# A change to a kernel

A Trainium2 kernel in raw Bass. Each change is traced through the code before it is run; then its result is given, and at the end why.

## The inputs

From the reference program:

~~~python
kernel_name = 'mk_adj_ffn_d1_adj_r2_6eced2'
~~~

The reference program's inputs, by name, type and shape:

~~~text
x: float32 [2048, 512]
adj: float32 [2048, 2048]
L0_ffn_shared_w1: float32 [1024, 512]
L0_ffn_shared_w2: float32 [512, 1024]
L0_ffn_expert_w1: float32 [8, 1024, 512]
L0_ffn_expert_w2: float32 [8, 512, 1024]
L0_ffn_router_w: float32 [8, 512]
L0_ffn_ln_gamma: float32 [512]
L0_ffn_ln_beta: float32 [512]
~~~

## The kernel

This version passes the check below. Parts that the changes do not touch are left out, as marked.

~~~python
from contextlib import ExitStack
import concourse.bass as bass
from concourse import mybir
ALU = mybir.AluOpType
ACT = mybir.ActivationFunctionType
F32 = mybir.dt.float32
F16 = mybir.dt.float16
BF16 = mybir.dt.bfloat16
I32 = mybir.dt.int32
I16 = mybir.dt.int16
AX_X = mybir.AxisListType.X
ds = bass.ds
P = 128
N = 2048
D = 512
F = 1024
E = 8
UNITS = E + 1
NT = N // P
DB = D // P
FB = F // P
EPS = 1e-5
QMIN = 1e-5
Z_GROUPS = [(0, 8, (0, 1, 2, 3, 4, 5, 6, 7)), (8, 4, (0, 1, 2, 3)), (12, 4, (4, 5, 0, 1))]
Y_GROUPS = [(0, 6), (6, 6), (12, 4)]
G0_COLS = Z_GROUPS[0][1] * P
REST = N - G0_COLS
UNROLL = 4
A_SCALE = 256.0
U_SCALE = 16.0
# ... lines 31 to 41 left out
ROUTED_TILES = N // P + E - 1
TILES = NT + ROUTED_TILES
BASE_W = D + 1
RING = 6
AHEAD = RING - 1
PAD = N
ROUTE_TILE = 12
def build(nc, x, adj, adj_t, w1, w2, router_t, gamma, beta, out):
    with ExitStack() as ctx:
        def sb(name, shape, dt):
            return ctx.enter_context(nc.sbuf_tensor(name, shape, dt))
        def sem(name):
            return ctx.enter_context(nc.semaphore(name))
        x1_dram = nc.dram_tensor("x1_scratch", [N, D], F32, kind="Internal").ap()
        h_dram = nc.dram_tensor("h_scratch", [N + P, 2 * D], F16, kind="Internal").ap()
        base_dram = nc.dram_tensor("base_scratch", [N + P, BASE_W], F32, kind="Internal").ap()
# ... lines 58 to 62 left out
        HALF = REST // 2
# ... lines 64 to 66 left out
        a_in = region[:, o:o + 4 * 2 * N].bitcast(F32).rearrange("p (b n) -> p b n", b=4); o += 8 * N
        t_in = region[:, o:o + 2 * 2 * N].bitcast(F32).rearrange("p (b n) -> p b n", b=2)
# ... lines 69 to 71 left out
        xhat = zreg[:, :].bitcast(F32).rearrange("p (t d) -> p t d", t=NT)
# ... lines 73 to 80 left out
        hl_z = work[:, 0:4 * G0_COLS].rearrange("p (b h n) -> p b h n", b=2, h=2)
# ... lines 82 to 98 left out
        part = [work[:, 0:2 * HALF], work[:, 2 * HALF:4 * HALF], hb[:, 0, :], hb[:, 1, :]]
        part = [v.rearrange("p (h n) -> p h n", h=2) for v in part]
# ... lines 101 to 107 left out
        mv4 = sb("mv4", [P, UNROLL, 2], F32)
        r4 = sb("r4", [P, 4, UNROLL], F32)
# ... lines 110 to 113 left out
        power = sb("power", [P, UNROLL], F32)
# ... lines 115 to 163 left out
        before = sb("before", [P, E, E], F32)
        unit = sb("unit", [1, TILES], I32)
        bank = [ctx.enter_context(nc.psum_tensor(f"bank{i}", [P, 512], F32)) for i in range(8)]
        acc = [bank[i][:, :] for i in range(8)]
        pst = [bank[6][:, :].bitcast(F16), bank[7][:, :].bitcast(F16)]
        pst16 = [bank[6][:, :].bitcast(I16), bank[7][:, :].bitcast(I16)]
        ps_h = [[bank[4], bank[5]], [bank[0], bank[1]]]
        ps_y = [bank[2], bank[3]]
        ps_r = bank[7]
        ps_lg = [bank[7], bank[6]]
        CNT0, LIST0 = 64, 256
        ps_cnt = bank[7][:, CNT0:CNT0 + (NT + 1) * E].rearrange("p (t e) -> p t e", e=E)
        ps_list = bank[7][:, LIST0:LIST0 + ROUTED_TILES]
        x_in = [sem("x_in0"), sem("x_in1")]
        small_in = sem("small_in")
        a_loaded = [sem(f"a_loaded{i}") for i in range(4)]
        t_loaded = [sem(f"t_loaded{i}") for i in range(2)]
        consts = sem("consts")
        const0 = sem("const0")
        tri_ok = sem("tri_ok")
        xh_seq = sem("xh_seq")
        xab_ok = sem("xab_ok")
        nm_ok = sem("nm_ok")
        xv_ok = sem("xv_ok")
        xr_ok = sem("xr_ok")
        xc_ok = sem("xc_ok")
        xn_ok = sem("xn_ok")
# ... lines 191 to 196 stand in the diff
        deg_ok = sem("deg_ok")
        deg_root = sem("deg_root")
        dinv_ok = sem("dinv_ok")
        uhi_ok = sem("uhi_ok")
        ulo_ok = sem("ulo_ok")
        p1_step = sem("p1_step")
        parthi_ok = sem("parthi_ok")
        partlo_ok = sem("partlo_ok")
        rest_step = sem("rest_step")
        z_acc = sem("z_acc")
        zhi_ok = sem("zhi_ok")
        zlo_ok = sem("zlo_ok")
        at_loaded = [sem("at_loaded0"), sem("at_loaded1")]
        at_end_loaded = [sem(f"at_end_loaded{i}") for i in range(3)]
        athi_ok = sem("athi_ok")
        atlo_ok = sem("atlo_ok")
        p2_step = sem("p2_step")
        raw_loaded = [sem("raw_loaded0"), sem("raw_loaded1")]
        early_loaded = [sem(f"early_loaded{i}") for i in range(3)]
        abs_ok = sem("abs_ok")
        w_seq = sem("w_seq")
        tern_ok = sem("tern_ok")
        tr_ok = sem("tr_ok")
        turned = sem("turned")
# ... lines 221 to 271 left out
        adj_j = adj.rearrange("(j p) n -> j p n", p=P)
        adjt_j = adj_t.rearrange("(j p) n -> j p n", p=P)
        x_t = x.rearrange("(t p) d -> p t d", p=P)
# ... lines 275 to 277 left out
        XOPS = 2 * UNROLL
# ... lines 279 to 287 left out
        def early(rnd, s):
            if isinstance(rnd, int) and rnd < 2:
# ... lines 290 to 296 left out
                rnd += 1
            return early(rnd, q)
        def by_dma(q):
            return isinstance(q, int) and q < EARLY_CHUNKS and q % 2 == 1
        def turn_count(q):
            return q // 2 + 1 if isinstance(q, int) and q < EARLY_CHUNKS else q + 1 - EARLY_CHUNKS // 2
        def turn_bank(q, b):
            return q // 2 % 2 if isinstance(q, int) and q < EARLY_CHUNKS else b
        def later(g, m, s):
            q = EARLY_CHUNKS + STEPS * m + s
            if s == STEPS - 1:
                return q, 2, m
            if isinstance(m, int) and m == MIXED and s == STEPS - 2:
                return q, 2, EARLY0 - 1
            before = m <= MIXED if isinstance(m, int) else g == 0
            return q, 1, (2 * EARLY_W1 if before else 2 * EARLY_W1 - 1) + (STEPS - 1) * m + s
        block = ctx.enter_context(nc.Block())
        @block.sync
        def _(sp):
            def load_a(j, s, first):
                if not first:
                    sp.wait_ge(slo_ok, j - 3)
                sp.dma_start(a_in[:, s, :], adj_j[ds(j, 1), :, :].rearrange("a p n -> (a p) n")).then_inc(a_loaded[s], 16)
                if not (first and s < 2):
# ... lines 321 to 335 stand in the diff
                    if s == 0:
                        load_x(i + 1)
            for s in range(UNROLL):
                load_a(NT - UNROLL + s, s, False)
            sp.dma_start(gb[:, 0, :], gamma.rearrange("(a d) -> a d", a=1).to_broadcast([P, D])).then_inc(small_in, 16)
            sp.dma_start(gb[:, 1, :], beta.rearrange("(a d) -> a d", a=1).to_broadcast([P, D])).then_inc(small_in, 16)
            sp.dma_start(rt[:, :, :], router_t.rearrange("(b p) e -> p b e", p=P)).then_inc(small_in, 16)
            def turn(q):
                q, kind, c = early_at(q)
                dst = (w1t if kind == 1 else w2t)[:, ds(c * CHUNK, CHUNK)]
                sp.wait_ge(tern_ok, q + 1)
                sp.dma_start(dst.bitcast(I16).rearrange("p (k r) -> p k r", r=P), steps16[:, q % 2, :], transpose=True
                             ).then_inc(turned, 16)
            def load_early(rnd, s):
                q, kind, c = early(rnd, s)
                if q >= 3:
                    sp.wait_ge(tern_ok, q - 2)
                    if by_dma(q - 3):
                        turn(q - 3)
                if kind == 1:
                    sp.dma_start(raw_early[q % 3].rearrange("p (a d) -> p a d", a=2),
                                 w1_c[c, :, :, :]).then_inc(early_loaded[q % 3], 16)
                else:
                    sp.dma_start(raw_early[q % 3], w2_c[c, :, :]).then_inc(early_loaded[q % 3], 16)
            def load_w(chunk, b):
                q, kind, c = chunk
                sp.wait_ge(tern_ok, q - 1)
                if kind == 1:
# ... lines 364 to 371 left out
            def macro(g, m, first):
                c0, nc_ = Y_GROUPS[g][0] * P, Y_GROUPS[g][1] * P
                for s in range(STEPS):
# ... lines 375 to 377 left out
                    elif not (first and s < 2):
                        sp.wait_ge(atlo_ok, STEPS * m + s - 1)
                    sp.dma_start(at_end[:, j % 3, :] if g == 2 else at[:, s % 2, 0:nc_],
                                 adjt_j[ds(j, 1), :, c0:c0 + nc_].rearrange("a p n -> (a p) n")
                                 ).then_inc(at_end_loaded[j % 3] if g == 2 else at_loaded[s % 2], 16)
                    if isinstance(m, int) and m == 0 and s < 2:
                        turn(EARLY_CHUNKS - 3 + 2 * s)
                    if not (isinstance(m, int) and m == IDLE):
                        load_w(later(g, m - (g == 2), s), s % 2)
                if g == 0:
                    if first:
                        sp.wait_ge(z_acc, NT)
                    sp.dma_start(xg_r[:, ds(3 * m, 3), :], x_t[:, ds(3 * m, 3), :]).then_inc(xg_in, 16)
# ... lines 391 to 417 left out
            for b in range(2):
                sp.wait_ge(tern_ok, 2 * CHUNKS - 1 + b)
                sp.dma_start(raw[:, b, :].rearrange("p (t d) -> p t d", d=D), x_t[:, 12 + 2 * b:14 + 2 * b, :]
# ... lines 421 to 445 left out
            sp.dma_start(s2bc[:, 0, :], s2_dram[ds(u, 1), :].to_broadcast([P, D])).then_inc(s2_in[0], 16)
        @block.gpsimd
        def _(pool):
            def pool_wait(s, value):
                pool.wait_ge(s, value)
                pool.sem_inc(pool_waits, 1)
            nc.gpsimd.memset(ident[:], 0.0).then_inc(const0, 1)
            nc.gpsimd.memset(ident2[:], 0.0).then_inc(const0, 1)
            nc.gpsimd.memset(ones[:], 1.0).then_inc(const0, 1)
            nc.gpsimd.memset(before[:, :, :], 1.0).then_inc(const0, 1)
            nc.gpsimd.memset(s2[:, :], 0.0).then_inc(const0, 1)
            pool.wait_ge(const0, 5)
            nc.gpsimd.affine_select(out=ident[:], in_=ident[:], compare_op=ALU.not_equal, fill=1.0, base=0,
                                    pattern=[[-1, P]], channel_multiplier=1).then_inc(consts, 1)
            nc.gpsimd.affine_select(out=ident2[:], in_=ident2[:], compare_op=ALU.not_equal, fill=2.0,
                                    base=0, pattern=[[-1, P]], channel_multiplier=1).then_inc(consts, 1)
            nc.gpsimd.affine_select(out=tri[:], in_=ones[:], compare_op=ALU.is_gt, fill=0.0, base=0,
                                    pattern=[[1, P]], channel_multiplier=-1).then_inc(consts, 1)
            nc.gpsimd.memset(unit[:, 0:NT], 0).then_inc(consts, 1)
            nc.gpsimd.memset(power[:, :], -0.5).then_inc(consts, 1)
            nc.gpsimd.affine_select(out=before[:, :, :], in_=before[:, :, :], compare_op=ALU.is_gt, fill=0.0, base=0,
                                    pattern=[[1, E], [-1, E]], channel_multiplier=0).then_inc(consts, 1)
            nc.gpsimd.iota(first_of[:, :], pattern=[[-1, E]], base=E, channel_multiplier=0,
# ... lines 469 to 476 stand in the diff
            def add_identity(j):
                i, s = divmod(j, UNROLL)
                if j < Z_GROUPS[0][1]:
                    pool.wait_ge(sum_ok, j + 1)
                    square = a_in[:, s, j * P:(j + 1) * P]
                else:
                    pool.wait_ge(rest_ok, j + 1)
# ... lines 484 to 492 stand in the diff
                    add_identity(UNROLL * i + s + 1)
                x_root(i + 1)
            for s in range(UNROLL - 1):
                degree_root(NT - UNROLL + s + 1, (s + 1) % 2)
                add_identity(NT - UNROLL + s + 1)
            def norm_pair(t, alone=False, pair=None):
                pair = t // 2 if pair is None else pair
                pool.wait_ge(ln_var, pair + 1)
                nc.gpsimd.tensor_tensor(rb[:, :, 1], rb[:, :, 0], power[:, 0:2], ALU.pow).then_inc(ln_root, 1)
                for b in range(2):
                    if alone:
                        pool.wait_ge(h_ok, t + b + 1)
                        pool.wait_ge(h_stored[b], slot_count(t + b, b))
                        nc.gpsimd.tensor_copy(hb[:, b, 0:D], xb[:, b, :]).then_inc(hhi_ok, 1)
                    pool.wait_ge(hhi_ok, t + b + 1)
                    nc.gpsimd.tensor_tensor(hb[:, b, D:2 * D], xb[:, b, :], hb[:, b, 0:D],
                                            ALU.subtract).then_inc(hlo_ok, 1)
                for b in range(2):
                    pool_wait(hlo_ok, t + b + 1)
                    pool.dma_start(h_dram[ds((t + b) * P, P), :], hb[:, b, :]).then_inc(h_stored[b], 16)
            pool.wait_ge(small_in, 48)
            with pool.Fori(0, Y_GROUPS[2][0] // 2) as i:
                norm_pair(2 * i, pair=i)
# ... lines 516 to 522 left out
            pool.dma_start(h_dram[N:N + P, :], zero_row[:, 0:D].bitcast(F16)).then_inc(pads_stored, 16)
            pool.dma_start(base_dram[N:N + P, :], zero_row).then_inc(pads_stored, 16)
# ... lines 525 to 543 left out
            def scatter(n):
                pool_wait(y_ok, n + 1)
                pool.indirect_dma_start(out=out, out_offset=tokens(n), in_=o_t[:, n % 2, :], in_offset=None,
                                        bounds_check=N - 1, oob_is_err=False).then_inc(out_stored[n % 2], 16)
            for n in range(NT, NT + SLOTS):
                gather_h(n)
            pool.wait_ge(gate_stored, 16)
            for b in range(2):
                pool_wait(y_stored[b], 16 * NT // 2)
            for b in range(2):
                gather_base(NT + b)
            gather_h(NT + SLOTS)
            for n in range(NT, TILES):
                if n + SLOTS + 1 < TILES:
                    gather_h(n + SLOTS + 1)
                scatter(n)
                if n + 2 < TILES:
                    gather_base(n + 2)
            for b in range(2):
                pool.wait_ge(out_stored[b], 16 * ((ROUTED_TILES + 1 - b) // 2))
        @block.scalar
        def _(act):
            def high_s(j, b, first):
                act.wait_ge(sum_ok, j + 1)
                if j < Z_GROUPS[0][1]:
                    act.wait_ge(diag_ok, j + 1)
                if not first:
                    act.wait_ge(p1_step, j - 1)
                    act.wait_ge(slo_ok, j - 1)
                nc.scalar.activation(hl_z[:, b % 2, 0, :], a_in[:, b, 0:G0_COLS], ACT.Copy, scale=A_SCALE).then_inc(shi_ok, 1)
# ... lines 574 to 580 stand in the diff
                nc.scalar.activation(u_hi[:, ds(j * D, D)], xj, ACT.Copy, scale=dinv[:, ds(j, 1)]).then_inc(uhi_ok, 1)
            def x_moment(batch, k):
                s = k % UNROLL
                n = 2 * UNROLL * (batch - 1) + k
                if k == 0:
                    act.wait_ge(x_in[1], 16 * batch)
                if not (isinstance(batch, int) and batch == 1 and k == 0):
                    act.wait_ge(xab_ok, n)
                xt = xhat[:, ds(UNROLL * batch + s, 1), :].rearrange("p a d -> p (a d)")
# ... lines 590 to 600 stand in the diff
                        for k in BEFORE.get(s, ()):
                            x_moment(i + 1, k)
# ... lines 603 to 609 stand in the diff
            def part_high(k):
                if k < 2:
                    act.wait_ge(rest_ok, NT)
                    act.wait_ge(diag_ok, NT)
                    act.wait_ge(p1_step, NT - 1)
                elif k >= 4:
                    act.wait_ge(rest_step, k - 3 - (k - 3 >= NT))
                    if k - 3 == NT:
                        act.wait_ge(z_acc, Z_GROUPS[2][0])
                nc.scalar.activation(part[k % 4][:, 0, :], kept[:, k // NT, k % NT, :], ACT.Copy,
                                     scale=A_SCALE).then_inc(parthi_ok, 1)
            def z_high(g):
                t0, count, banks = Z_GROUPS[g]
                for k in range(count):
                    act.wait_ge(z_acc, t0 + k + 1)
                    nc.scalar.activation(z_hi[:, t0 + k, :], acc[banks[k]], ACT.Copy,
                                         scale=dinvz[:, t0 + k:t0 + k + 1]).then_inc(zhi_ok, 1)
            def sums(chunk, b, src, first=False):
                q, kind, c = chunk
                if not first:
                    act.wait_ge(tern_ok, q - 1)
                for a in range(2):
                    if not (isinstance(q, int) and q == 0 and a == 0):
                        act.wait_ge(abs_ok, 2 * q + a)
# ... lines 634 to 667 left out
            def high(g, J, b, first=False):
# ... lines 669 to 675 left out
                else:
                    act.wait_ge(at_loaded[b], 8 * (J - b) + 16)
                    if not first:
                        act.wait_ge(p2_step, J - 1)
                nc.scalar.activation(dst, src, ACT.Copy, scale=A_SCALE).then_inc(athi_ok, 1)
            def macro(g, m, first, norm_t=None, x1_from=None):
                high_step = 0 if g < 2 or x1_from is not None else 1
                for s in range(STEPS):
                    b = s % 2
                    if not (first and s < 2) and (s != 1 or x1_from is None):
                        high(g, STEPS * m + s, b)
                    past = g == 2 and not (isinstance(m, int) and m == IDLE)
                    mm = m - past
                    if s >= LAG:
                        if not (isinstance(m, int) and m == IDLE):
                            store_w(later(g, mm, s - LAG), (s - LAG) % 2)
                    elif first and s:
                        store_w(early(ROUNDS - 1, s - LAG + early_count(ROUNDS - 1)), (s - LAG) % 2)
                    elif not (first or isinstance(m, int) and m == IDLE + 1):
                        store_w(later(g, mm - 1, s - LAG + STEPS), (s - LAG) % 2)
                    if not (isinstance(m, int) and m == IDLE):
# ... lines 697 to 704 left out
            def h_high(t, b):
                act.wait_ge(h_ok, t + 1)
                if not (isinstance(t, int) and t < 2):
# ... lines 708 to 715 left out
            def store_s2(part, c0, c1, base):
                act.wait_ge(s2t_ok, part + 1)
                for k in range(4):
                    act.dma_start(s2_rows[k, c0:c1, :], s2t[32 * k + c0 - base:32 * k + c1 - base, :]
                                  ).then_inc(s2_stored[part], 16)
# ... lines 721 to 743 left out
            nc.scalar.activation(junk[:, 0:1], power[:, 0:1], ACT.Silu)
            store_x1(2, xg_z)
            def tile(n, b, lead):
                for half in range(2):
                    act.wait_ge(pre_ok, 2 * n + half + 1)
                    if lead >= 1:
                        act.wait_ge(h1lo_ok, 2 * n + half - 1)
                    cols = slice(half * 512, half * 512 + 512)
# ... lines 752 to 757 left out
                    act.wait_ge(h1_ok, 2 * n + half + 1)
                    nc.scalar.activation(h1hl[:, b, 0, cols], h1[:, cols], ACT.Copy, scale=U_SCALE).then_inc(h1hi_ok, 1)
# ... lines 760 to 762 left out
            def store_gate():
                act.wait_ge(gate_ok, 1)
                act.dma_start(base_dram[0:N, D:D + 1].rearrange("(t p) a -> p (t a)", p=P), gate,
# ... lines 766 to 770 left out
            def shared_tile(n, r):
                tile(n, r % 2, min(n, 2) if isinstance(n, int) else 2)
                if not (isinstance(n, int) and n < 2):
                    next_base(n, r % 2)
                if not (isinstance(n, int) and n == 0):
# ... lines 776 to 780 left out
                for b in range(2):
                    shared_tile(2 * i + b, b)
            act.wait_ge(l_ok, NT + 1)
            nc.scalar.activation(ex[:, :, :], lg[:, :, :], ACT.Exp).then_inc(e_ok, 1)
            for n in range(ROUTE_TILE, NT):
                shared_tile(n, n % 2)
                if n == ROUTE_TILE:
                    store_gate()
            tile(NT, 0, 2)
            shared_store(NT - 1, 1)
            tile(NT + 1, 1, 2)
            with act.Fori(NT // 2 + 1, TILES // 2) as i:
                for b in range(2):
                    tile(2 * i + b, b, 2)
            tile(TILES - 1, 0, 2)
        @block.vector
        def _(dve):
            def chained(ins, s, value):
                ins.then_inc(s, 1)
                dve.wait_ge(s, value)
            dve.wait_ge(consts, 7)
            def x_stats(batch, s):
                t = UNROLL * batch + s
                chained(nc.vector.bn_stats(st4[:, s, :], xhat[:, ds(t, 1), :].rearrange("p a d -> p (a d)")),
# ... lines 805 to 835 stand in the diff
                                               in1=halves(t_in[:, b, G0_COLS:N]), op0=ALU.mult, op1=ALU.add,
                                               accum_out=rs[:, b, 1:2]).then_inc(rest_ok, 1)
                deg, safe = dv[:, b, 1:2], dv[:, b, 2:3]
                dve.wait_ge(sum_ok, j + 1)
                dve.wait_ge(rest_ok, j + 1)
                chained(nc.vector.tensor_scalar(deg, rs[:, b, 0:1], rs[:, b, 1:2], 0.5, ALU.add, ALU.mult), deg_seq, j + 1)
                nc.vector.tensor_scalar(safe, deg, 1.0, 1e-30, ALU.add, ALU.max).then_inc(deg_ok, 1)
            def dinv_of(j, b):
                deg, root = dv[:, b, 1:2], dv[:, b, 3:4]
# ... lines 845 to 887 stand in the diff
            dve.wait_ge(dinv_ok, NT)
            nc.vector.tensor_scalar(dinvz[:, :], dinv[:, :], 0.5 / A_SCALE, None, ALU.mult).then_inc(dinvz_ok, 1)
            def part_low(k):
                dve.wait_ge(parthi_ok, k + 1)
                nc.vector.scalar_tensor_tensor(out=part[k % 4][:, 1, :], in0=kept[:, k // NT, k % NT, :],
                                               scalar=A_SCALE, in1=part[k % 4][:, 0, :], op0=ALU.mult,
                                               op1=ALU.subtract).then_inc(partlo_ok, 1)
            def z_low(g):
                t0, count, banks = Z_GROUPS[g]
                for k in range(count):
                    dve.wait_ge(zhi_ok, t0 + k + 1)
                    nc.vector.scalar_tensor_tensor(out=z_lo[:, t0 + k, :], in0=acc[banks[k]],
                                                   scalar=dinvz[:, t0 + k:t0 + k + 1], in1=z_hi[:, t0 + k, :],
                                                   op0=ALU.mult, op1=ALU.subtract).then_inc(zlo_ok, 1)
            def ternary(chunk, b, src, first=False):
                q, kind, c = chunk
                base, n = WOPS * q, 0
                dve.wait_ge(abs_ok, 2 * q + 2)
                if kind == 1:
                    k, width, scale, total = 2, D, s1[:, ds(2 * c, 2)], asum[:, b, 0:2]
                else:
                    k, width, scale, total = 1, F, s2[:, ds(c, 1)], thr[:, b, 1, 1:2]
                    nc.vector.tensor_scalar(total, asum[:, b, 0:1], asum[:, b, 1:2], None, ALU.add).then_inc(w_seq, 1)
                    n += 1
                    dve.wait_ge(w_seq, base + n)
                nc.vector.tensor_scalar(scale, total, 1.0 / width, QMIN, ALU.mult, ALU.max)
                nc.vector.tensor_scalar(thr[:, b, 0, 0:k], total, 1.0 / width, QMIN, ALU.mult, ALU.max).then_inc(w_seq, 1)
# ... lines 915 to 919 left out
                if not first:
# ... lines 921 to 924 left out
                for a in range(k):
                    cols = slice(a * width, (a + 1) * width)
# ... lines 927 to 930 left out
                    ins = nc.vector.tensor_scalar(words, rows, thr[:, b, 0, a:a + 1], None, ALU.mult)
# ... lines 932 to 952 left out
            def turn_s2(part, done):
                dve.wait_ge(tern_ok, done)
                if part:
                    dve.wait_ge(s2_stored[part - 1], 64)
                nc.vector.transpose(s2t[:, :], s2[:, S2_FROM[part]:S2_FROM[part] + 32]).then_inc(s2t_ok, 1)
            def norm_parts(part, t, pair=None):
                pair = t // 2 if pair is None else pair
                if isinstance(t, int) and t >= 12:
# ... lines 961 to 963 left out
                if part == 0:
# ... lines 965 to 972 left out
                    nc.vector.tensor_scalar(rb[:, :, 0], mvb[:, :, 1], 1.0 + EPS, EPS * EPS, ALU.mult,
                                            ALU.add).then_inc(ln_var, 1)
                    return
                dve.wait_ge(ln_root, pair + 1)
                for b in range(2):
                    nc.vector.scalar_tensor_tensor(out=xb[:, b, :], in0=x1[b], scalar=mvb[:, b, 0:1], in1=gb[:, 0, :],
                                                   op0=ALU.subtract, op1=ALU.mult).then_inc(ln_normed, 1)
                for b in range(2):
                    dve.wait_ge(ln_normed, t + b + 1)
                    nc.vector.scalar_tensor_tensor(out=xb[:, b, :], in0=xb[:, b, :], scalar=rb[:, b, 1:2],
                                                   in1=gb[:, 1, :], op0=ALU.mult, op1=ALU.add).then_inc(h_ok, 1)
            def low(g, J, b):
# ... lines 985 to 989 left out
                nc.vector.scalar_tensor_tensor(out=dst[:, 1, :], in0=src, scalar=A_SCALE, in1=dst[:, 0, :],
                                               op0=ALU.mult, op1=ALU.subtract).then_inc(atlo_ok, 1)
            NORM_STEPS = {0: (), 1: (0, 2), 2: (0, 2)}
            def macro(g, m, norm_t=None, x1_from=None, norm_pair=None):
                for s in range(STEPS):
                    b = s % 2
                    if not (isinstance(m, int) and m == 0 and s < 2) and (s != 1 or x1_from is None):
# ... lines 997 to 1000 left out
                    if not (isinstance(m, int) and m == IDLE):
# ... lines 1002 to 1004 left out
            def x1_of_group(g, xg):
# ... lines 1006 to 1010 left out
                for k in range(count):
                    if g == 2 and k % 2 == 0:
                        dve.wait_ge(xz_in[k // 2], 16)
                    nc.vector.scalar_tensor_tensor(out=xg[:, k, :], in0=acc[k], scalar=1.0 / (A_SCALE * U_SCALE),
                                                   in1=x_rows[:, k, :], op0=ALU.mult, op1=ALU.add).then_inc(x1_ok, 1)
            r_n = [0]
            def rstep(ins):
                r_n[0] += 1
                chained(ins, r_seq, r_n[0])
# ... lines 1020 to 1043 left out
            def tile(n, b, shared, lead, u, between=()):
                for half in range(2):
                    dve.wait_ge(m1_ok, n + 1)
                    if lead >= 1:
                        dve.wait_ge(h1_ok, 2 * n + half - 1)
                    nc.vector.tensor_tensor(
                        pre[:, half * 512:(half + 1) * 512].rearrange("p (f t) -> p f t", f=4),
                        ps_h[b][half][:, :].rearrange("p (f t) -> p f t", f=4),
                        s1[:, ds(u * FB + half * 4, 4)].rearrange("p (f a) -> p f a", a=1).to_broadcast([P, 4, P]),
                        ALU.mult).then_inc(pre_ok, 1)
                for work_, *args in between:
                    work_(*args)
                for half in range(2):
                    dve.wait_ge(h1hi_ok, 2 * n + half + 1)
                    cols = slice(half * 512, half * 512 + 512)
                    nc.vector.scalar_tensor_tensor(out=h1hl[:, b, 1, cols], in0=h1[:, cols], scalar=U_SCALE,
                                                   in1=h1hl[:, b, 0, cols], op0=ALU.mult,
                                                   op1=ALU.subtract).then_inc(h1lo_ok, 1)
            def route(n, r=None):
# ... lines 1063 to 1065 left out
                chained(nc.vector.tensor_reduce(row(lg), lgs[:, 0:3 * E].rearrange("p (a e) -> p e a", e=E),
                                                AX_X, ALU.add), l_seq, LO * n + 1)
                chained(nc.vector.tensor_reduce(mx[:, ds(n, 1)], row(lg), AX_X, ALU.max), l_seq, LO * n + 2)
                nc.vector.scalar_tensor_tensor(out=row(key), in0=row(lg), scalar=mx[:, ds(n, 1)], in1=first_of[:, :],
                                               op0=ALU.is_equal, op1=ALU.mult).then_inc(l_ok, 1)
            def output(n, b, shared, lead):
# ... lines 1072 to 1082 left out
                chained(nc.vector.scalar_tensor_tensor(out=scaled, in0=ps_y[b][:, :], scalar=1.0 / U_SCALE, in1=scale,
                                                       op0=ALU.mult, op1=ALU.mult), y_seq, n + 1)
                if shared:
                    nc.vector.tensor_tensor(base_t[:, b, 0:D], base_t[:, b, 0:D], scaled, ALU.add).then_inc(y_ok, 1)
                else:
                    nc.vector.scalar_tensor_tensor(out=o_t[:, b, :], in0=scaled, scalar=base_t[:, b, D:D + 1],
                                                   in1=base_t[:, b, 0:D], op0=ALU.mult, op1=ALU.add).then_inc(y_ok, 1)
            def shared_tile(n, r, routes=(), between=()):
                lead = min(n, 2) if isinstance(n, int) else 2
                tile(n, r % 2, True, lead, 0, between)
                if not (isinstance(n, int) and n == 0):
                    output(n - 1, (r + 1) % 2, True, min(n - 1, 2) if isinstance(n, int) else 2)
                for t in routes:
                    route(t, None if isinstance(t, int) else r + AHEAD)
# ... lines 1097 to 1109 left out
            def rs_(ins):
                q[0] += 1
                chained(ins, rt_seq, q[0])
# ... lines 1113 to 1121 left out
            rs_(nc.vector.tensor_scalar(til[:, 0, :], ps_cnt[:, NT, :], float(P - 1), None, ALU.add))
# ... lines 1123 to 1125 left out
            rs_(nc.vector.tensor_tensor(ahead_of, til[:, 1:2, :].to_broadcast([P, E, E]), before[:, :, :], ALU.mult))
            rs_(nc.vector.tensor_reduce(til[:, 2, :], ahead_of, AX_X, ALU.add))
            rs_(nc.vector.tensor_scalar(til[:, 0, :], til[:, 2, :], float(P), None, ALU.mult))
            rs_(nc.vector.tensor_tensor(sel[:, :, :], ps_cnt[:, 0:NT, :], til[:, 0:1, :].to_broadcast([P, NT, E]),
                                        ALU.add))
            rs_(nc.vector.tensor_tensor(sel[:, :, :], sel[:, :, :], hot16[:, 0:NT, :], ALU.mult))
            rs_(nc.vector.tensor_reduce(top, sel[:, :, :], AX_X, ALU.add))
# ... lines 1133 to 1145 left out
            nc.vector.tensor_tensor(tile_tok, tile_tok, column(tok_pad, ROUTED_TILES), ALU.mult).then_inc(slots_ok, 1)
            dve.wait_ge(e_ok, 1)
            rs_(nc.vector.tensor_reduce(se, ex[:, :, :], AX_X, ALU.add))
# ... lines 1149 to 1152 left out
            rs_(nc.vector.tensor_reduce(tacc, past, AX_X, ALU.add))
            nc.vector.tensor_copy(unit[:, NT:TILES], tacc).then_inc(unit_ok, 1)
            def list_of_tokens():
                dve.wait_ge(list_ok, 1)
                nc.vector.tensor_scalar(lst, ps_list, float(PAD), None, ALU.add).then_inc(lst_ok, 1)
# ... lines 1158 to 1180 left out
        def _(pe):
# ... lines 1182 to 1185 left out
            def block_j(j, s, start, last_one=False):
                pe.wait_ge(ulo_ok, j + 1)
                for k in range(Z_GROUPS[0][1]):
                    c = slice(k * P, (k + 1) * P)
                    last = parts(acc[k], hl_z[:, s % 2, 0, c], hl_z[:, s % 2, 1, c], u_hi[:, ds(j * D, D)],
                                 u_lo[:, ds(j * D, D)], start)
                    if last_one:
                        last.then_inc(z_acc, 1)
                if not last_one:
                    last.then_inc(p1_step, 1)
            pe.wait_ge(consts, 7)
            def turn_w(chunk, b, first):
# ... lines 1198 to 1202 left out
                if not isinstance(q, int) or q >= EARLY_CHUNKS:
# ... lines 1204 to 1206 left out
                for k in range(8):
                    dst = (k % 4) * 2 + k // 4 if kind == 1 else k
                    last = nc.tensor.transpose(pst[bank_][:, dst * P:(dst + 1) * P], tern[:, b, k * P:(k + 1) * P], ident[:, :])
                last.then_inc(tr_ok, 1)
# ... lines 1211 to 1214 left out
            def early_round(g, rnd, first):
                t0, count, banks = Z_GROUPS[g]
                opening, closing = rnd == 2 * (g - 1), rnd == 2 * g - 1
                for k8 in range(ROUND_STEPS):
                    j = ROUND_STEPS * (rnd - 2 * (g - 1)) + k8
                    pe.wait_ge(partlo_ok, ROUND_STEPS * rnd + k8 + 1)
                    opens, closes = opening and k8 == 0, closing and k8 == ROUND_STEPS - 1
                    for k in range(count):
                        if opens:
                            pe.wait_ge(zlo_ok, EVICTED[g][k])
                        s_jk = [part[k8 % 4][:, h, k * P:(k + 1) * P] for h in range(2)]
                        last = parts(acc[banks[k]], *s_jk, u_hi[:, ds(j * D, D)], u_lo[:, ds(j * D, D)], opens)
                        if closes:
                            last.then_inc(z_acc, 1)
                    if not closes:
                        last.then_inc(rest_step, 1)
                    if k8 < (EARLY if g == 1 else EARLY + EARLY_W1) and not (first and k8 == 0):
# ... lines 1232 to 1237 left out
                        turn_w(chunk, (k8 - 1) % 2, first and k8 <= 2)
# ... lines 1239 to 1243 left out
            def macro(g, m, first):
                t0, count = Y_GROUPS[g]
                for s in range(STEPS):
                    b = s % 2
                    late_turn = first and g == 1 and s == 1
                    idle = isinstance(m, int) and m == IDLE
                    if s and not (late_turn or idle):
                        turn_w(later(g, m - (g == 2), s - 1), (s - 1) % 2, False)
                    elif s == 0 and isinstance(m, int) and m == 0:
                        turn_w(early(ROUNDS - 1, early_count(ROUNDS - 1) - 1), 1, False)
                    elif s == 0 and not (isinstance(m, int) and m == IDLE + 1):
# ... lines 1255 to 1259 left out
                    opens = first and s == 0 and g == 0
                    for k in (2, 3, 4, 5, 0, 1) if opens else range(count):
                        if opens:
                            pe.wait_ge(zlo_ok, Z_LAST[k])
                        if first and s == 0 and g:
                            pe.wait_ge(x1_ok, Y_GROUPS[g - 1][0] + k + 1)
                        c = slice(k * P, (k + 1) * P)
                        s_jk = [(hl_end[:, j % 3, h, c] if g == 2 else hl[:, b, h, c]) for h in range(2)]
                        last = parts(acc[k], *s_jk, zj_hi, zj_lo, first and s == 0)
                    last.then_inc(p2_step, 1)
# ... lines 1270 to 1281 left out
            def first_product(n, u):
# ... lines 1283 to 1286 left out
                for f in range(FB):
                    for d in range(DB):
                        w = w1t[:, ds(u * (4 * CHUNK) + (f // 2) * CHUNK + d * 2 * P + (f % 2) * P, P)]
                        for h in range(2):
                            c = (h * DB + d) * P
                            last = nc.tensor.matmul(ps_h[b][f // 4][:, (f % 4) * P:(f % 4 + 1) * P], w,
                                                    ht[n % RING][:, c:c + P], start=(f % 4 == 0 and d == 0 and h == 0),
                                                    stop=False, skip_group_check=True)
                last.then_inc(m1_ok, 1)
            def logits(n):
# ... lines 1297 to 1300 left out
                for d in range(DB):
                    for h in range(2):
                        c = (h * DB + d) * P
                        last = nc.tensor.matmul(lgs[:, 0:3 * E], ht[n % RING][:, c:c + P],
                                                r3[:, d, :, :].rearrange("p a e -> p (a e)"),
                                                start=(d == 0 and h == 0), stop=False, skip_group_check=True)
                last.then_inc(r_ok, 1)
            def second_product(n, u, ahead=None):
# ... lines 1309 to 1312 left out
                for f in range(FB):
# ... lines 1314 to 1316 left out
                    for h in range(2):
                        last = nc.tensor.matmul(ps_y[b][:, :].rearrange("p (d c) -> p d c", d=DB),
                                                h1hl[:, b, h, f * P:(f + 1) * P], w,
                                                start=(f == 0 and h == 0), stop=False, skip_group_check=True)
                last.then_inc(m2_ok, 1)
# ... lines 1322 to 1351 left out
            for t in range(1, NT + 1):
                last = nc.tensor.matmul(ps_r[:, CNT0 + t * E:CNT0 + (NT + 1) * E], ones[:, :],
                                        hot_all[:, 0:(NT + 1 - t) * E], start=False, stop=t == NT, skip_group_check=True)
            last.then_inc(cnt_ok, 1)
# ... lines 1356 to 1359 left out
            for t in range(NT):
                last = nc.tensor.matmul(ps_list, lane_hot[:, :, t], tile_tok[:, t, :], start=t == 0, stop=t == NT - 1,
                                        skip_group_check=True)
            last.then_inc(list_ok, 1)
# ... lines 1364 to 1374 left out
def kernel(x, adj, L0_ffn_shared_w1, L0_ffn_shared_w2, L0_ffn_expert_w1, L0_ffn_expert_w2, L0_ffn_router_w,
# ... lines 1376 to 1392 left out
    out = nc.dram_tensor("out", (N, D), F32, kind="ExternalOutput").ap()
# ... lines 1394 to 1396 left out
~~~

## The check

Each version is built for the chip and then run in the instruction-level simulator with its race detector on. The run must end, and the outputs must be finite and agree with the reference within bounds. A version can fail by a data race, a semaphore race, a deadlock, NaN or inf, wrong values, a read of memory that it has not written, or a refusal by the build. The simulator fills memory that was never written with NaN and refuses most reads of bytes that still belong to an earlier tile. The race detector takes semaphore waits and drains, with what follows from them, as order. Queue order serves between TensorE's matmuls and transposes, except in the row-tile case below; on another engine it does not order a compute instruction's write after an earlier compute instruction's read, whatever the distance. It also counts as data races, when nothing orders them, two engines on one PSUM bank and 32-partition quadrant, reads included; two matmuls from different row tiles of one tiling mode into one bank and quadrant; and two Pool instructions in which different Q7 cores both read or both write the same 16 partitions, the cores being counted from each operand's start partition. A wait on an engine's compute instruction covers its earlier compute instructions. Most reads of SBUF or PSUM bytes last written under another tensor's name are refused, padding included.

## Change 1, to the kernel above

~~~diff
--- before.py
+++ after.py
@@ -191,6 +191,9 @@
         sum_ok = sem("sum_ok")
         rest_ok = sem("rest_ok")
         diag_ok = sem("diag_ok")
+        first_half = sem("first_half")
+        first_rest = sem("first_rest")
+        x_rest = sem("x_rest")
         shi_ok = sem("shi_ok")
         slo_ok = sem("slo_ok")
         deg_seq = sem("deg_seq")
@@ -321,15 +324,19 @@
                     sp.wait_ge(rest_ok, j - 1)
                 sp.dma_start(t_in[:, s % 2, :], adjt_j[ds(j, 1), :, :].rearrange("a p n -> (a p) n")
                              ).then_inc(t_loaded[s % 2], 16)
-            load_a(0, 0, True)
-            sp.dma_start(xhat[:, 0:UNROLL, :], x_t[:, 0:UNROLL, :]).then_inc(x_in[0], 16)
+            for c in (slice(0, G0_COLS), slice(G0_COLS, N)):
+                half = first_half if c.start == 0 else first_rest
+                sp.dma_start(a_in[:, 0, c], adj_j[0, :, c]).then_inc(half, 16)
+                sp.dma_start(t_in[:, 0, c], adjt_j[0, :, c]).then_inc(half, 16)
+            sp.dma_start(xhat[:, 0:1, :], x_t[:, 0:1, :]).then_inc(x_in[0], 16)
             def load_x(batch):
                 sp.dma_start(xhat[:, ds(UNROLL * batch, UNROLL), :], x_t[:, ds(UNROLL * batch, UNROLL), :]
                              ).then_inc(x_in[1], 16)
             load_a(1, 1, True)
+            sp.dma_start(xhat[:, 1:UNROLL, :], x_t[:, 1:UNROLL, :]).then_inc(x_rest, 16)
+            load_a(2, 2, True)
             load_x(1)
-            for s in range(2, UNROLL):
-                load_a(s, s, True)
+            load_a(3, 3, True)
             with sp.Fori(1, NT // UNROLL - 1) as i:
                 for s in range(UNROLL):
                     load_a(UNROLL * i + s, s, False)
@@ -469,8 +476,11 @@
                            allow_small_or_imprecise_dtypes=True).then_inc(consts, 1)
             pool.wait_ge(consts, 7)
             def x_root(batch):
-                pool.wait_ge(xv_ok, batch + 1)
+                pool.wait_ge(xv_ok, batch + 2)
                 nc.gpsimd.tensor_tensor(r4[:, 1, :], r4[:, 0, :], power[:, :], ALU.pow).then_inc(xr_ok, 1)
+            def x_first_root(part, c):
+                pool.wait_ge(xv_ok, part + 1)
+                nc.gpsimd.tensor_tensor(r4[:, 1, c], r4[:, 0, c], power[:, c], ALU.pow).then_inc(xr_ok, 1)
             def degree_root(j, b):
                 pool.wait_ge(deg_ok, j + 1)
                 nc.gpsimd.tensor_tensor(dv[:, b, 3:4], dv[:, b, 2:3], power[:, 0:1], ALU.pow).then_inc(deg_root, 1)
@@ -484,9 +494,10 @@
                     g, c = divmod(j * P - G0_COLS, REST // 2)
                     square = kept[:, g, j, c:c + P]
                 nc.gpsimd.tensor_tensor(square, square, ident2[:, :], ALU.add).then_inc(diag_ok, 1)
+            add_identity(0)
             degree_root(0, 0)
-            add_identity(0)
-            x_root(0)
+            x_first_root(0, slice(0, 1))
+            x_first_root(1, slice(1, UNROLL))
             for i in range(NT // UNROLL - 1):
                 for s in range(UNROLL):
                     degree_root(UNROLL * i + s + 1, (s + 1) % 2)
@@ -574,7 +585,7 @@
             def high_u(i, s):
                 j = UNROLL * i + s
                 xj = xhat[:, ds(j, 1), :].rearrange("p a d -> p (a d)")
-                act.wait_ge(xc_ok, i + 1)
+                act.wait_ge(xc_ok, 1 if j == 0 else i + 2)
                 nc.scalar.activation(xj, xj, ACT.Identity, bias=r4[:, 3, s:s + 1], scale=r4[:, 2, s:s + 1]).then_inc(xn_ok, 1)
                 act.wait_ge(dinv_ok, j + 1)
                 act.wait_ge(xn_ok, j + 1)
@@ -590,11 +601,12 @@
                 if k < UNROLL:
                     nc.scalar.activation(junk[:, :], xt, ACT.Copy, accum_out=xsum[:, 0, s:s + 1]).then_inc(xab_ok, 1)
                 else:
-                    act.wait_ge(nm_ok, batch + 1)
+                    act.wait_ge(nm_ok, batch + 2)
                     nc.scalar.activation(junk[:, :], xt, ACT.Square, bias=mv4[:, s, 0:1],
                                          accum_out=xsum[:, 1, s:s + 1]).then_inc(xab_ok, 1)
             BEFORE = {3: (6, 7)}
             AFTER = {0: (0, 1, 2), 1: (3,), 2: (4, 5)}
+            AFTER_FIRST = {1: (0, 1), 2: (2, 3, 4, 5)}
             def stream_round(i, last):
                 for s in range(UNROLL):
                     if not last:
@@ -603,7 +615,7 @@
                     high_s(UNROLL * i + s, s, isinstance(i, int) and i == 0 and s < 2)
                     high_u(i, s)
                     if not last:
-                        for k in AFTER.get(s, ()):
+                        for k in (AFTER if i else AFTER_FIRST).get(s, ()):
                             x_moment(i + 1, k)
             for i in range(NT // UNROLL):
                 stream_round(i, i == NT // UNROLL - 1)
@@ -805,31 +817,41 @@
                         xh_seq, XOPS * batch + 2 * s + 1)
                 dve.sem_inc(dve_waits, 1)
                 nc.vector.bn_aggr(mv4[:, s, :], st4[:, s, :]).then_inc(xh_seq, 1)
-            def x_first():
-                dve.wait_ge(xh_seq, XOPS)
-                nc.vector.tensor_scalar(r4[:, 0, :], mv4[:, :, 1], EPS, None, ALU.add).then_inc(xv_ok, 1)
-                chained(nc.vector.tensor_scalar(mv4[:, :, 0], mv4[:, :, 0], -1.0, None, ALU.mult), nm_ok, 1)
+            def x_first(part, c):
+                dve.wait_ge(xh_seq, 2 * c.stop)
+                nc.vector.tensor_scalar(r4[:, 0, c], mv4[:, c, 1], EPS, None, ALU.add).then_inc(xv_ok, 1)
+                chained(nc.vector.tensor_scalar(mv4[:, c, 0], mv4[:, c, 0], -1.0, None, ALU.mult), nm_ok, part + 1)
+            def x_first_scales(part, c):
+                dve.wait_ge(xr_ok, part + 1)
+                nc.vector.tensor_scalar(r4[:, 2, c], r4[:, 1, c], U_SCALE, None, ALU.mult)
+                nc.vector.scalar_tensor_tensor(out=r4[:, 3, c], in0=mv4[:, c, 0], scalar=U_SCALE, in1=r4[:, 1, c],
+                                               op0=ALU.mult, op1=ALU.mult).then_inc(xc_ok, 1)
             def x_mean(batch):
                 dve.wait_ge(xab_ok, 2 * UNROLL * batch - UNROLL)
                 nc.vector.tensor_scalar(mv4[:, :, 0], xsum[:, 0, :], -1.0 / D, None, ALU.mult).then_inc(nm_ok, 1)
             def x_var(batch):
                 dve.wait_ge(xab_ok, 2 * UNROLL * batch)
                 nc.vector.tensor_scalar(r4[:, 0, :], xsum[:, 1, :], 1.0 / D, EPS, ALU.mult, ALU.add).then_inc(xv_ok, 1)
-            def x_scales(batch, first):
-                dve.wait_ge(xr_ok, batch + 1)
-                if not first:
-                    dve.wait_ge(nm_ok, batch + 1)
-                    dve.wait_ge(xn_ok, UNROLL * batch)
+            def x_scales(batch):
+                dve.wait_ge(xr_ok, batch + 2)
+                dve.wait_ge(nm_ok, batch + 2)
+                dve.wait_ge(xn_ok, UNROLL * batch)
                 nc.vector.tensor_scalar(r4[:, 2, :], r4[:, 1, :], U_SCALE, None, ALU.mult)
                 nc.vector.scalar_tensor_tensor(out=r4[:, 3, :], in0=mv4[:, :, 0], scalar=U_SCALE, in1=r4[:, 1, :],
                                                op0=ALU.mult, op1=ALU.mult).then_inc(xc_ok, 1)
             def sums_of(j, s):
                 b = s % 2
-                dve.wait_ge(a_loaded[s], 4 * (j - s) + 16)
-                dve.wait_ge(t_loaded[b], 8 * (j - b) + 16)
+                opening = isinstance(j, int) and j == 0
+                if opening:
+                    dve.wait_ge(first_half, 32)
+                else:
+                    dve.wait_ge(a_loaded[s], 4 * (j - s) + (16 if s else 0))
+                    dve.wait_ge(t_loaded[b], 8 * (j - b) + (16 if b else 0))
                 nc.vector.scalar_tensor_tensor(out=a_in[:, s, 0:G0_COLS], in0=a_in[:, s, 0:G0_COLS], scalar=1.0,
                                                in1=t_in[:, b, 0:G0_COLS], op0=ALU.mult, op1=ALU.add,
                                                accum_out=rs[:, b, 0:1]).then_inc(sum_ok, 1)
+                if opening:
+                    dve.wait_ge(first_rest, 32)
                 halves = lambda v: v.rearrange("p (g n) -> p g n", g=2)
                 nc.vector.scalar_tensor_tensor(out=kept[:, :, ds(j, 1), :].rearrange("p g j n -> p g (j n)"),
                                                in0=halves(a_in[:, s, G0_COLS:N]), scalar=1.0,
@@ -845,43 +867,60 @@
                 dve.wait_ge(deg_root, j + 1)
                 nc.vector.scalar_tensor_tensor(out=dinv[:, ds(j, 1)], in0=deg, scalar=-1.0, in1=root,
                                                op0=ALU.is_gt, op1=ALU.mult).then_inc(dinv_ok, 1)
-            def lows(j, s):
+            def low_s(j, s):
                 b = s % 2
                 dve.wait_ge(shi_ok, j + 1)
                 nc.vector.scalar_tensor_tensor(out=hl_z[:, b, 1, :], in0=a_in[:, s, 0:G0_COLS], scalar=A_SCALE,
                                                in1=hl_z[:, b, 0, :], op0=ALU.mult, op1=ALU.subtract).then_inc(slo_ok, 1)
+            def low_u(j):
                 xj = xhat[:, ds(j, 1), :].rearrange("p a d -> p (a d)")
                 dve.wait_ge(uhi_ok, j + 1)
                 nc.vector.scalar_tensor_tensor(out=u_lo[:, ds(j * D, D)], in0=xj, scalar=dinv[:, ds(j, 1)],
                                                in1=u_hi[:, ds(j * D, D)], op0=ALU.mult,
                                                op1=ALU.subtract).then_inc(ulo_ok, 1)
+            def stream_step(i, s, last):
+                j = UNROLL * i + s
+                more = s < UNROLL - 1 or not last
+                if more:
+                    sums_of(j + 1, (s + 1) % UNROLL)
+                if not last and s == 2:
+                    x_mean(i + 1)
+                if not last and s == 3:
+                    x_var(i + 1)
+                low_s(j, s)
+                low_u(j)
+                if more:
+                    dinv_of(j + 1, (s + 1) % 2)
             def stream_round(i, last):
                 for s in range(UNROLL):
-                    j = UNROLL * i + s
-                    more = s < UNROLL - 1 or not last
-                    first = isinstance(i, int) and i == 0 and s == 0
-                    if first:
-                        lows(j, s)
-                    if more:
-                        sums_of(j + 1, (s + 1) % UNROLL)
-                    if not last and s == 2:
-                        x_mean(i + 1)
-                    if not last and s == 3:
-                        x_var(i + 1)
-                    if not first:
-                        lows(j, s)
-                    if more:
-                        dinv_of(j + 1, (s + 1) % 2)
+                    stream_step(i, s, last)
                 if not last:
-                    x_scales(i + 1, False)
+                    x_scales(i + 1)
+            one, others = slice(0, 1), slice(1, UNROLL)
             sums_of(0, 0)
             dve.wait_ge(x_in[0], 16)
-            for s in range(UNROLL):
+            x_stats(0, 0)
+            x_first(0, one)
+            low_s(0, 0)
+            dinv_of(0, 0)
+            x_first_scales(0, one)
+            dve.wait_ge(x_rest, 16)
+            x_stats(0, 1)
+            low_u(0)
+            for s in range(2, UNROLL):
                 x_stats(0, s)
-            x_first()
-            dinv_of(0, 0)
-            x_scales(0, True)
-            stream_round(0, False)
+            x_first(1, others)
+            sums_of(1, 1)
+            x_first_scales(1, others)
+            for s in range(1, UNROLL - 1):
+                low_s(s, s)
+                dinv_of(s, s % 2)
+                low_u(s)
+                sums_of(s + 1, s + 1)
+            x_mean(1)
+            dinv_of(UNROLL - 1, 1)
+            stream_step(0, UNROLL - 1, False)
+            x_scales(1)
             with dve.Fori(1, NT // UNROLL - 1) as i:
                 stream_round(i, False)
             stream_round(NT // UNROLL - 1, True)
~~~

### Trace

1. Hunks in order:
 - New semaphores `first_half`, `first_rest`, `x_rest`.
 - SP: block 0 of `a_in`/`t_in` is loaded as column halves 0:1024 and 1024:2048. Row tile 0 of `xhat` goes on `x_in[0]`, tiles 1..3 on `x_rest`, and `load_x(1)` now follows `load_a(2, 2, True)`.
 - Pool: `x_root` waits `batch + 2`; `x_first_root(part, c)` is new; `add_identity(0)` now precedes `degree_root(0, 0)`.
 - Act: `xc_ok` and `nm_ok` thresholds shift by one; `AFTER_FIRST` applies at i = 0.
 - DVE: `x_first` and its scales are split in two; thresholds in `x_scales` and `sums_of` change; `lows` becomes `low_s` and `low_u`; round 0 is unrolled in a new order.

2. Do the load counts still match? Block 0 no longer increments `a_loaded[0]` or `t_loaded[0]`. For slot 0, `4 * (j - s) + (16 if s else 0)` gives 16 at j=4, 32 at j=8 and 48 at j=12; the loads there are the first, second and third. Slot 1 gives 16 at j=1 and 32 at j=5. For `t_loaded[0]`, j=2 asks 16 and j=4 asks 32; for `t_loaded[1]`, j=1 asks 16 and j=3 asks 32. All match. In the `Fori`, `opening` is false because j is symbolic.

3. `first_half` is shared by two DMAs in flight. The Trainium skill's DMA page warns that an intermediate value says nothing about which bytes landed. The only wait is 32, the full sum of both, and `first_rest` has its own 32. Neither is reused in the printed lines. The slices `adj_j[0, :, c]` and `a_in[:, 0, c]` are both [128, 1024]. This closes.

4. Can the second half be read early, or the tiles be overwritten early? DVE waits `first_rest` before its second reduction. Load 2 overwrites `t_in[:, 0]` only after `rest_ok` ≥ 1, which is posted by the second reduction and covers the first. Load 4 overwrites `a_in[:, 0]` after `slo_ok` ≥ 1. That comes from `low_s(0, 0)`, after both reductions, and it waited `shi_ok` 1, which follows Act's read and, through `diag_ok`, the Pool add.

5. Counters of the split normalisation. `xv_ok`: parts give 1 and 2, `x_var(1)` gives 3, and `x_root(1)` waits 3. `xr_ok`: 1, 2, then 3, with `x_scales(1)` waiting 3. `nm_ok`: chained 1 and 2, `x_mean(1)` gives 3, and Act's k=4 waits 3. `xc_ok`: j=0 waits 1, j=1..3 wait 2, and round 1 waits 3 from `x_scales(1)`. For a middle and last trip, batch 2 and batch 3 ask 4 and 5, the matching posts. `xh_seq`: part 0 waits 2 when only two increments have been issued; part 1 waits 8 after four `x_stats`. Each counter has one producing engine.

6. Does round 0 deadlock? DVE posts `sum_ok` 1, `rest_ok` 1 and `deg_ok` 1, then `xv_ok` 1, and then blocks in `low_s(0, 0)` on `shi_ok` 1. Pool runs `add_identity(0)` on `sum_ok` 1; Act then has `sum_ok` 1 and `diag_ok` 1 and posts `shi_ok` 1. Pool goes on to `deg_root` 1 and `xr_ok` 1, so `dinv_of(0, 0)` and the first scales run. Act's `high_u(0)` gets `xc_ok` 1 and `dinv_ok` 1 and posts `uhi_ok` 1, which `low_u(0)` needs. `x_rest` is issued by SP before the `rest_ok` wait of `load_a(2)`.

7. Next, Pool waits `xv_ok` 2 before `degree_root(1, 1)`. DVE posts it in `x_first(1, others)`, before `sums_of(1, 1)` and before needing `deg_root` 2, so there is no cycle. Act's second trip needs `sum_ok` 2, `diag_ok` 2, `xc_ok` 2 and `dinv_ok` 2. DVE supplies `xc_ok` before `low_s(1, 1)` and `dinv_ok` between that and `low_u(1)`.

8. Act moments 0 and 1 follow s=1 and need `x_in[1]` 16; SP issues that after `rest_ok` 1. Moments 2 and 3 follow s=2, raising `xab_ok` to 4; k=4 needs `nm_ok` 3. DVE reaches `x_mean(1)` after `low_u(2)` and `sums_of(3, 3)`, neither of which needs moments 4 or 5. Moments 6 and 7 precede `high_s(3)`, so `x_var(1)` gets `xab_ok` 8 before DVE's `low_s(3)`. Pool's `x_root(1)` is reached after degree 4, whose `deg_ok` 5 comes from `sums_of(4, 0)`. The waits resolve.

9. Does PE read early? `block_j` waits only `ulo_ok`, j + 1. In every new path `low_s(j)` precedes `low_u(j)`, including j=0, so that wait covers `hl_z`. Reuse for j=2: Act waits `p1_step` 1 and `slo_ok` 1 before rewriting the high half, and DVE waits `shi_ok` 3. `p1_step` 1 needs only `ulo_ok` 1, already posted.

10. Same-engine write after read on DVE, where queue order does not count. `sums_of(2, 2)` rewrites `dv[:, 0, 1:2]`, read by `dinv_of(0, 0)`. `dinv_ok` 1 reaches Act, and `uhi_ok` 1 returns in `low_u(0)`, before that write. `dinv_of(1, 1)` against `sums_of(3, 3)`: `low_u(1)` waits `uhi_ok` 2 in between. `dinv_of(2, 0)` against `sums_of(4, 0)`: `low_u(2)` waits 3. `dinv_of(3, 1)` against `sums_of(5, 1)`: `low_u(3)` waits 4. `rs` reuse is covered by the chained `deg_seq`.

11. `mv4[:, :, 0]` is rewritten by `x_mean(1)`. Its last readers are `x_first_scales`; `xc_ok` 1 and 2 gate Act, and `uhi_ok` 1 and 2 come back to DVE first. `r4[:, 0]` is rewritten by `x_var(1)` after DVE waited `xr_ok` 2, which follows Pool's reads. Pool's batch-1 write of `r4[:, 1]` follows `xv_ok` 3, later than the DVE reads. `r4[:, 2:4]` is rewritten after `xn_ok` 4. Pool's `safe` read of `dv` precedes the `deg_root` wait.

12. `xhat` tile 0 is normalised in place after its `bn_stats`, through `xc_ok` 1. Tiles 1..3 load into other bytes; Act reaches them through `xc_ok` 2, which follows DVE's `x_rest` wait. `xsum` for batch 2 is rewritten after `nm_ok` 4, later than `x_var(1)`. `junk` writes remain serialised by `xab_ok`.

13. Operand legality: slices [128, 1] and [128, 3] are fp32 SBUF, start at partition 0, and the Pool operands touch no PSUM. Every Pool pair maps the same cores to the same partitions. The three semaphores add to a total not fully printed; the skill gives 256 per core and the visible list is well under that. Left-out lines might hold another wait on the shifted counters; none is printed.

14. The riskiest new access is `sums_of(s + 1, s + 1)` overwriting `dv` soon after `dinv_of`; it closes on `dve.wait_ge(uhi_ok, j + 1)` in `low_u`. The counter shifts agree everywhere they are printed and no cycle was found. The forecast is a pass, with the remaining doubt in the unprinted lines.

Verdict before the run: it passes the check (chance of passing: 88 in 100).

### Result

The version failed with a semaphore race.

~~~text
SemaphoreRace: SP (I-100) increments semaphore 101:x_in1 from 16 to 32 and is not ordered after Activation (I-1499)'s wait for it >= 16, which can be met by SP (I-63) (incremented it to 16) and also by this update: on hardware the wait may pass after either.
~~~

## Trying a fix

The message names `x_in[1]`: `load_x(2)`, in SP's first `Fori` trip, raises it from 16 to 32 while Activation's batch-1 wait for 16 may be pending. SP has waited only `slo_ok` 1 and `rest_ok` 3 in `load_a(4)`; Activation waits after `high_u(0, 1)`, whose `uhi_ok` 2 DVE takes only after `sums_of(2, 2)`. Before the change, `load_x(1)` preceded `load_a(2, 2, True)`, whose completion `sums_of(2, 2)` awaits; likely that ordered the first increment too. Moving `load_x(1)` behind that load removed this cover, so the later increment is ordered after neither the wait nor its counted increment. A repair can supply one order. Waiting on `xab_ok` from batch i's first moment before `load_x(i + 1)` orders the wait itself, covers batch 3 likewise and keeps the new load order.

~~~diff
--- before.py
+++ after.py
@@ -342,4 +342,5 @@
                     load_a(UNROLL * i + s, s, False)
                     if s == 0:
+                        sp.wait_ge(xab_ok, 2 * UNROLL * (i - 1) + 1)
                         load_x(i + 1)
             for s in range(UNROLL):
~~~

SP waits `xab_ok` 1 before `load_x(2)` and 9 before `load_x(3)`. Activation posts these after its waits for `x_in[1]` 16 and 32, so both later increments are ordered. No cycle appears: moment 0 of batch 1 needs blocks 0 and 1, that of batch 2 needs block 4, and all are issued by then. Holding load 5 until the moment is posted blocks neither. The remaining risk is a second race in the split opening that this message hid. Chance of passing: 86 in 100.

The patched version passed the check.

The run confirms that an edge through `xab_ok` removes the race; no chip ran the patched version. It cures `load_x(2)`; at `load_x(3)`, already ordered behind the completion of `load_x(2)` through load 5, the wait is extra. Load 5 now also waits for a moment. The first try's "only after `sums_of(2, 2)`" is false: `low_u(1)` takes `uhi_ok` 2 before it, though Activation posts that before the wait. "Likely" there marks a cover that the patched run did not test.

## Why change 1 failed

An increment that a `>=` wait does not count is safe once it is ordered after the wait, or after the increments that the wait counted.

Before the change the wait stood behind `high_u(0, 0)`, and the DVE had taken only `uhi_ok` 1 by `rest_ok` 3, so the wait itself was unordered there too. The second form held: `load_x(1)` preceded `load_a(2, 2, True)` on SP. The Trainium skill's DMA page says that a semaphore increment lands only after every earlier write from its DMA engine, and both 128-partition loads use all 16.

The change moved two things. The load order dropped this cover. `AFTER_FIRST` put the wait behind `high_u(0, 1)`; with `AFTER`, `low_u(1)`, now ahead of `sums_of(2, 2)`, would have given the first form.

The same page warns that two DMAs in flight on one semaphore can fill a count before the first has landed. A chip could therefore read stale rows of tiles 4 to 7 (not run).

The trace in hindsight. Step 8 went wrong. It visited the wait and closed it with "need `x_in[1]` 16; SP issues that after `rest_ok` 1". That shows only that the wait can be met. It assumed that no other load could help to meet it.

Step 3 cited the skill's warning about intermediate values, but applied it only to `first_half` and `first_rest`. `x_in[1]`, raised by a load per batch, was never put to that test.

The printed code was enough to raise the question. `load_x(i + 1)` under `if s == 0` gives `load_x(2)` after `rest_ok` 3. Step 10 had already set `uhi_ok` 2 as the event taken in `low_u(1)`, and Act's batch-1 wait stands behind that activation. Step 1 had listed that `load_x(1)` now follows `load_a(2, 2, True)`, yet no step asked what the old place had ordered.

Step 14's "no cycle was found" holds, but for semaphores its pass rested on counts and deadlock alone. Step 12 is loose: only moments 4 to 7 wait `nm_ok` 4. Moments 0 to 3 of batch 2 rewrite `xsum[:, 0]` behind `nm_ok` 3, which already covers the read in `x_mean(1)`, so no fault follows.

To carry over. When a change delays a `>=` wait on a semaphore that several loads increment in turn, or moves one of those loads, check that the next load's increment is ordered after that wait, or after the increments it counts, through some chain; matching totals and freedom from deadlock do not show it.
